# Synchronisation of the GPSIMD row gathers in the GRU, GCN and soft-attention phases

A Trainium2 kernel in raw Bass, reviewed for correctness before it was run.

## The reference

~~~python
import numpy as np
import jax
import jax.numpy as jnp
def _softmax(x, axis=-1):
    return jax.nn.softmax(x, axis=axis)
def _gelu(x):
    return jax.nn.gelu(x, approximate=True)
def _silu(x):
    return jax.nn.silu(x)
def _sigmoid(x):
    return jax.nn.sigmoid(x)
def _layernorm(x, axis=-1, eps=1e-05):
    m = jnp.mean(x, axis=axis, keepdims=True)
    v = jnp.var(x, axis=axis, keepdims=True)
    return (x - m) / jnp.sqrt(v + eps)
def _scatter_add(tgt, idx, src, axis=0):
    return tgt.at[idx].add(src)
def _segment_sum(src, seg, n):
    return jax.ops.segment_sum(src, seg, n)
kernel_name = 'mk_gnn_preln_d4_gnn_r8_dc490e'
def setup_inputs(seed: int=0):
    np.random.seed(seed)
    _w = jnp.asarray
    def _rec_inputs():
        import jax
        import jax.numpy as jnp
        _gk = jax.random.key(seed)
        x = -0.000202 + 1 * jax.random.normal(jax.random.fold_in(_gk, 1), (12500, 128), jnp.float32)
        src = jax.random.randint(jax.random.fold_in(_gk, 2), (200000,), 0, 12500, jnp.int32)
        dst = jax.random.randint(jax.random.fold_in(_gk, 3), (200000,), 0, 12500, jnp.int32)
        _o = jnp.argsort(dst, stable=True)
        src = src[_o]
        dst = dst[_o]
        edge_attr_64 = -8.16379e-05 + 0.999858 * jax.random.normal(jax.random.fold_in(_gk, 12), (200000, 64), jnp.float32)
        edge_type_50 = jax.random.randint(jax.random.fold_in(_gk, 14), (200000,), 0, 50, jnp.int32)
        edge_type_9 = jax.random.randint(jax.random.fold_in(_gk, 15), (200000,), 0, 9, jnp.int32)
        return (x, src, dst, edge_attr_64, edge_type_50, edge_type_9)
    x, src, dst, edge_attr_64, edge_type_50, edge_type_9 = _rec_inputs()
    def _L0_gnn_setup():
        import jax, jax.numpy as jnp
        import numpy as np
        NUM_EDGE_TYPES = 8
        HIDDEN = 128
        N_NODES = 6250
        N_EDGES = 75000
        def _gru_cell(x, h, W_ih, W_hh, b_ih, b_hh):
            H = h.shape[-1]
            gi = x @ W_ih.T + b_ih
            gh = h @ W_hh.T + b_hh
            i_r, i_z, i_n = (gi[:, :H], gi[:, H:2 * H], gi[:, 2 * H:])
            h_r, h_z, h_n = (gh[:, :H], gh[:, H:2 * H], gh[:, 2 * H:])
            r = jax.nn.sigmoid(i_r + h_r)
            z = jax.nn.sigmoid(i_z + h_z)
            n = jnp.tanh(i_n + r * h_n)
            return (1.0 - z) * n + z * h
        key = jax.random.key(seed)
        ks = jax.random.split(key, 10)
        H = HIDDEN
        h = jax.random.normal(ks[0], (N_NODES, H), dtype=jnp.float32)
        edge_index = jax.random.randint(ks[1], (2, N_EDGES), 0, N_NODES, dtype=jnp.int32)
        edge_type = jax.random.randint(ks[2], (N_EDGES,), 0, NUM_EDGE_TYPES + 1, dtype=jnp.int32)
        s = 1.0 / np.sqrt(H)
        W_msg = jax.random.uniform(ks[3], (H, H), jnp.float32, -s, s)
        b_msg = jax.random.uniform(ks[4], (H,), jnp.float32, -s, s)
        edge_embed = jax.random.normal(ks[5], (NUM_EDGE_TYPES + 1, H), dtype=jnp.float32)
        W_ih = jax.random.uniform(ks[6], (3 * H, H), jnp.float32, -s, s)
        W_hh = jax.random.uniform(ks[7], (3 * H, H), jnp.float32, -s, s)
        b_ih = jax.random.uniform(ks[8], (3 * H,), jnp.float32, -s, s)
        b_hh = jax.random.uniform(ks[9], (3 * H,), jnp.float32, -s, s)
        return {'h': h, 'edge_index': edge_index, 'edge_type': edge_type, 'num_nodes': N_NODES, 'W_msg': W_msg, 'b_msg': b_msg, 'edge_embed': edge_embed, 'W_ih': W_ih, 'W_hh': W_hh, 'b_ih': b_ih, 'b_hh': b_hh}
    _L0_gnn_all = _L0_gnn_setup()
    _L0_gnn_in = {k: v for k, v in _L0_gnn_all.items() if k in ('W_msg', 'b_msg', 'edge_embed', 'W_ih', 'W_hh', 'b_ih', 'b_hh')}
    del _L0_gnn_all
    def _L1_gnn_setup():
        import jax, jax.numpy as jnp
        import numpy as np
        N_NODES = 12500
        N_EDGES = 400000
        DIM = 128
        LN_EPS = 1e-05
        key = jax.random.key(seed)
        k1, k2, k3, k4 = jax.random.split(key, 4)
        x = jax.random.normal(k1, (N_NODES, DIM), dtype=jnp.float32)
        edge_index = jax.random.randint(k2, (2, N_EDGES), 0, N_NODES, dtype=jnp.int64)
        scale = 1.0 / np.sqrt(DIM)
        W = jax.random.uniform(k3, (DIM, DIM), minval=-scale, maxval=scale, dtype=jnp.float32)
        b = jax.random.uniform(k4, (DIM,), minval=-scale, maxval=scale, dtype=jnp.float32)
        gamma = jnp.ones((DIM,), dtype=jnp.float32)
        beta = jnp.zeros((DIM,), dtype=jnp.float32)
        return {'x': x, 'edge_index': edge_index, 'W': W, 'b': b, 'gamma': gamma, 'beta': beta}
    _L1_gnn_all = _L1_gnn_setup()
    _L1_gnn_in = {k: v for k, v in _L1_gnn_all.items() if k in ('W', 'b', 'gamma', 'beta')}
    del _L1_gnn_all
    def _L2_gnn_setup():
        import jax, jax.numpy as jnp
        import numpy as np
        N_ENT = 2048
        N_REL = 50
        D = 128
        B = 4
        E = 32768
        key = jax.random.key(seed)
        k1, k2, k3, k4, k5, k6 = jax.random.split(key, 6)
        x = jax.random.normal(k1, (N_ENT, D), dtype=jnp.float32)
        bases = jax.random.normal(k2, (B, D, D), dtype=jnp.float32) * 0.05
        comps = jax.random.normal(k3, (N_REL, B), dtype=jnp.float32)
        alpha = jax.random.normal(k4, (N_REL, 1), dtype=jnp.float32)
        edge_index = jax.random.randint(k5, (2, E), 0, N_ENT, dtype=jnp.int64)
        edge_type = jax.random.randint(k6, (E,), 0, N_REL, dtype=jnp.int64)
        return {'x': x, 'bases': bases, 'comps': comps, 'alpha': alpha, 'edge_index': edge_index, 'edge_type': edge_type}
    _L2_gnn_all = _L2_gnn_setup()
    _L2_gnn_in = {k: v for k, v in _L2_gnn_all.items() if k in ('bases', 'comps', 'alpha')}
    del _L2_gnn_all
    def _L3_gnn_setup():
        import jax, jax.numpy as jnp
        import numpy as np
        N_NODES = 12500
        N_EDGES = 200000
        NDIM_IN = 128
        EDIMS = 64
        NDIM_OUT = 128
        NUM_HEADS = 4
        HEAD_DIM = NDIM_OUT // NUM_HEADS
        key = jax.random.key(seed)
        ks = jax.random.split(key, 10)
        in_dim = NDIM_IN + EDIMS
        b1 = float(np.sqrt(6.0 / (in_dim + NDIM_OUT)))
        b2 = float(np.sqrt(6.0 / (NDIM_OUT + NDIM_OUT)))
        bav = float(np.sqrt(6.0 / (NUM_HEADS + HEAD_DIM)))
        return {'nfeats': jax.random.normal(ks[0], (N_NODES, NDIM_IN), dtype=jnp.float32), 'efeats': jax.random.normal(ks[1], (N_EDGES, EDIMS), dtype=jnp.float32), 'src': jax.random.randint(ks[2], (N_EDGES,), 0, N_NODES, dtype=jnp.int32), 'dst': jax.random.randint(ks[3], (N_EDGES,), 0, N_NODES, dtype=jnp.int32), 'W_proj_w': jax.random.uniform(ks[4], (NDIM_OUT, in_dim), jnp.float32, -b1, b1), 'W_proj_b': jnp.zeros((NDIM_OUT,), jnp.float32), 'attn_vec': jax.random.uniform(ks[5], (NUM_HEADS, HEAD_DIM), jnp.float32, -bav, bav), 'W_out_w': jax.random.uniform(ks[6], (NDIM_OUT, NDIM_OUT), jnp.float32, -b2, b2), 'W_out_b': jnp.zeros((NDIM_OUT,), jnp.float32), 'ln_gamma': jnp.ones((NDIM_OUT,), jnp.float32), 'ln_beta': jnp.zeros((NDIM_OUT,), jnp.float32)}
    _L3_gnn_all = _L3_gnn_setup()
    _L3_gnn_in = {k: v for k, v in _L3_gnn_all.items() if k in ('W_proj_w', 'W_proj_b', 'attn_vec', 'W_out_w', 'W_out_b', 'ln_gamma', 'ln_beta')}
    del _L3_gnn_all
    return {'x': x, 'src': src, 'dst': dst, 'edge_attr_64': edge_attr_64, 'edge_type_50': edge_type_50, 'edge_type_9': edge_type_9, 'L0_gnn_W_msg': _L0_gnn_in['W_msg'], 'L0_gnn_b_msg': _L0_gnn_in['b_msg'], 'L0_gnn_edge_embed': _L0_gnn_in['edge_embed'], 'L0_gnn_W_ih': _L0_gnn_in['W_ih'], 'L0_gnn_W_hh': _L0_gnn_in['W_hh'], 'L0_gnn_b_ih': _L0_gnn_in['b_ih'], 'L0_gnn_b_hh': _L0_gnn_in['b_hh'], 'L1_gnn_W': _L1_gnn_in['W'], 'L1_gnn_b': _L1_gnn_in['b'], 'L1_gnn_gamma': _L1_gnn_in['gamma'], 'L1_gnn_beta': _L1_gnn_in['beta'], 'L2_gnn_bases': _L2_gnn_in['bases'], 'L2_gnn_comps': _L2_gnn_in['comps'], 'L2_gnn_alpha': _L2_gnn_in['alpha'], 'L3_gnn_W_proj_w': _L3_gnn_in['W_proj_w'], 'L3_gnn_W_proj_b': _L3_gnn_in['W_proj_b'], 'L3_gnn_attn_vec': _L3_gnn_in['attn_vec'], 'L3_gnn_W_out_w': _L3_gnn_in['W_out_w'], 'L3_gnn_W_out_b': _L3_gnn_in['W_out_b'], 'L3_gnn_ln_gamma': _L3_gnn_in['ln_gamma'], 'L3_gnn_ln_beta': _L3_gnn_in['ln_beta']}
def reference(x, src, dst, edge_attr_64, edge_type_50, edge_type_9, L0_gnn_W_msg, L0_gnn_b_msg, L0_gnn_edge_embed, L0_gnn_W_ih, L0_gnn_W_hh, L0_gnn_b_ih, L0_gnn_b_hh, L1_gnn_W, L1_gnn_b, L1_gnn_gamma, L1_gnn_beta, L2_gnn_bases, L2_gnn_comps, L2_gnn_alpha, L3_gnn_W_proj_w, L3_gnn_W_proj_b, L3_gnn_attn_vec, L3_gnn_W_out_w, L3_gnn_W_out_b, L3_gnn_ln_gamma, L3_gnn_ln_beta):
    import jax
    import jax.numpy as jnp
    def _L0_gnn_ref(h, edge_index, edge_type, num_nodes, W_msg, b_msg, edge_embed, W_ih, W_hh, b_ih, b_hh):
        import jax, jax.numpy as jnp
        import numpy as np
        NUM_EDGE_TYPES = 8
        HIDDEN = 128
        N_NODES = 6250
        N_EDGES = 75000
        def _gru_cell(x, h, W_ih, W_hh, b_ih, b_hh):
            H = h.shape[-1]
            gi = x @ W_ih.T + b_ih
            gh = h @ W_hh.T + b_hh
            i_r, i_z, i_n = (gi[:, :H], gi[:, H:2 * H], gi[:, 2 * H:])
            h_r, h_z, h_n = (gh[:, :H], gh[:, H:2 * H], gh[:, 2 * H:])
            r = jax.nn.sigmoid(i_r + h_r)
            z = jax.nn.sigmoid(i_z + h_z)
            n = jnp.tanh(i_n + r * h_n)
            return (1.0 - z) * n + z * h
        src = edge_index[0]
        dst = edge_index[1]
        src_h = h[src] @ W_msg.T + b_msg
        emb = edge_embed[jnp.clip(edge_type, 0, NUM_EDGE_TYPES)]
        msg = src_h + emb
        messages = jax.ops.segment_sum(msg, dst, num_segments=num_nodes)
        h_new = _gru_cell(messages, h[:num_nodes], W_ih, W_hh, b_ih, b_hh)
        result = jnp.zeros_like(h).at[:num_nodes].set(h_new)
        return result
    def _L1_gnn_ref(x, edge_index, W, b, gamma, beta):
        import jax, jax.numpy as jnp
        import numpy as np
        N_NODES = 12500
        N_EDGES = 400000
        DIM = 128
        LN_EPS = 1e-05
        N = x.shape[0]
        loops = jnp.arange(N, dtype=edge_index.dtype)
        row = jnp.concatenate([edge_index[0], loops])
        col = jnp.concatenate([edge_index[1], loops])
        deg = jax.ops.segment_sum(jnp.ones_like(col, dtype=x.dtype), col, num_segments=N)
        deg_inv_sqrt = jnp.where(deg > 0, jax.lax.rsqrt(jnp.maximum(deg, 1.0)), 0.0)
        norm = deg_inv_sqrt[row] * deg_inv_sqrt[col]
        msg = norm[:, None] * x[row]
        agg = jax.ops.segment_sum(msg, col, num_segments=N)
        out = agg @ W.T + b
        mean = jnp.mean(out, axis=-1, keepdims=True)
        var = jnp.mean(jnp.square(out - mean), axis=-1, keepdims=True)
        out = (out - mean) * jax.lax.rsqrt(var + LN_EPS) * gamma + beta
        return out
    def _L2_gnn_ref(x, bases, comps, alpha, edge_index, edge_type):
        import jax, jax.numpy as jnp
        import numpy as np
        N_ENT = 2048
        N_REL = 50
        D = 128
        B = 4
        E = 32768
        n = x.shape[0]
        row, col = (edge_index[0], edge_index[1])
        ones = jnp.ones(row.shape, x.dtype)
        deg = jax.ops.segment_sum(ones, row, num_segments=n)
        deg_inv = jnp.where(deg > 0, jax.lax.rsqrt(jnp.maximum(deg, 1.0)), 0.0)
        norm = deg_inv[row] * deg_inv[col]
        h_j = x[col]
        c_e = comps[edge_type]
        hj_b = c_e[:, :, None] * h_j[:, None, :]
        msg = jnp.einsum('ebd,bdf->ef', hj_b, bases)
        msg = msg * alpha[edge_type] * norm[:, None]
        out = jax.ops.segment_sum(msg, row, num_segments=n)
        return out
    def _L3_gnn_ref(nfeats, efeats, src, dst, W_proj_w, W_proj_b, attn_vec, W_out_w, W_out_b, ln_gamma, ln_beta):
        import jax, jax.numpy as jnp
        import numpy as np
        N_NODES = 12500
        N_EDGES = 200000
        NDIM_IN = 128
        EDIMS = 64
        NDIM_OUT = 128
        NUM_HEADS = 4
        HEAD_DIM = NDIM_OUT // NUM_HEADS
        N = nfeats.shape[0]
        H, D = attn_vec.shape
        x = jnp.concatenate([nfeats[src], efeats], axis=1)
        x_proj = (x @ W_proj_w.T + W_proj_b).reshape(-1, H, D)
        e = jnp.sum(x_proj * attn_vec, axis=-1)
        emax = jax.ops.segment_max(e, dst, num_segments=N)
        ex = jnp.exp(e - emax[dst])
        denom = jax.ops.segment_sum(ex, dst, num_segments=N)
        alpha = ex / denom[dst]
        m = (x_proj * alpha[:, :, None]).reshape(-1, H * D)
        h_neigh = jax.ops.segment_sum(m, dst, num_segments=N)
        h = jax.nn.relu((h_neigh + nfeats) @ W_out_w.T + W_out_b)
        mu = jnp.mean(h, axis=-1, keepdims=True)
        var = jnp.mean((h - mu) ** 2, axis=-1, keepdims=True)
        return (h - mu) * jax.lax.rsqrt(var + 1e-05) * ln_gamma + ln_beta
    edge_index = jnp.stack([src, dst])
    h = jnp.maximum(_layernorm(x, axis=-1), 0.0)
    x = x + _L0_gnn_ref(h, edge_index, edge_type_9, 12500, L0_gnn_W_msg, L0_gnn_b_msg, L0_gnn_edge_embed, L0_gnn_W_ih, L0_gnn_W_hh, L0_gnn_b_ih, L0_gnn_b_hh)
    h = jnp.maximum(_layernorm(x, axis=-1), 0.0)
    x = x + _L1_gnn_ref(h, edge_index, L1_gnn_W, L1_gnn_b, L1_gnn_gamma, L1_gnn_beta)
    h = jnp.maximum(_layernorm(x, axis=-1), 0.0)
    x = x + _L2_gnn_ref(h, L2_gnn_bases, L2_gnn_comps, L2_gnn_alpha, edge_index, edge_type_50)
    h = jnp.maximum(_layernorm(x, axis=-1), 0.0)
    x = x + _L3_gnn_ref(h, edge_attr_64, src, dst, L3_gnn_W_proj_w, L3_gnn_W_proj_b, L3_gnn_attn_vec, L3_gnn_W_out_w, L3_gnn_W_out_b, L3_gnn_ln_gamma, L3_gnn_ln_beta)
    return x
_drawn_inputs = setup_inputs
def setup_inputs(seed=0):
    import zlib
    import numpy as np
    out = dict(_drawn_inputs(seed))
    spreads = {'L1_gnn_gamma': (1.0, 0.2),
     'L1_gnn_beta': (0.0, 0.1),
     'L3_gnn_W_proj_b': (0.0, 0.1),
     'L3_gnn_W_out_b': (0.0, 0.1),
     'L3_gnn_ln_gamma': (1.0, 0.2),
     'L3_gnn_ln_beta': (0.0, 0.1)}
    factors = {'L0_gnn_b_ih': 6.321, 'L0_gnn_b_hh': 7.879}
    for name, (base, spread) in spreads.items():
        noise = np.random.default_rng([zlib.crc32(name.encode()), seed]).standard_normal(out[name].shape)
        drawn = base * np.exp(spread * noise) if base else spread * noise
        out[name] = jnp.asarray(drawn.astype(out[name].dtype))
    for name, factor in factors.items():
        out[name] = (out[name] * factor).astype(out[name].dtype)
    return out
~~~

## The kernel before

This version passed the check below.

Parts that the change does not touch are left out, as marked.

~~~python
from contextlib import ExitStack
import concourse.bass as bass
from concourse import mybir
P = 128
F = 128
J = 4
GE = P * J
W = 64
U = 4
GB = 8
R = 8
LAG = 2
DEN = 32
IB = 4
SC = 8
AB = 2
B = 2 * SC
Q = 4
COPIES = 4
T9 = 9
T50 = 50
HEADS = 4
HD = F // HEADS
ED = 64
BASES = 4
IDS = 5
EPS = 1e-5
FAR = -1.0e6
BIG = 1.0e30
ALU = mybir.AluOpType
ACT = mybir.ActivationFunctionType
AX_X = mybir.AxisListType.X
# ... lines 33 to 56 left out
WEIGHTS = {
# ... lines 58 to 61 left out
EARLY = ("msg_wT", "ih_wT", "hh_wT", "gcn_wT", "bases", "gate_b", "gcn_b", "gcn_gamma", "gcn_beta", "embed_b", "ones", "node_wT", "proj_b")
# ... lines 63 to 75 left out
def setup_phase(nc, S, a, t):
    NB, NGP, NT, N, TR = S.NB, S.NGP, S.NT, S.N, S.NR // P
# ... lines 78 to 80 left out
    CHUNKS = 4
    cuts = [full_n * q // CHUNKS for q in range(CHUNKS + 1)]
    ends = cuts[:CHUNKS] + [TR]
    with ExitStack() as c:
        sb = lambda n, s, d=F32: c.enter_context(nc.sbuf_tensor(f"setup_{n}", s, d))
        sem = lambda n: c.enter_context(nc.semaphore(n))
# ... lines 87 to 106 left out
        ps_small = c.enter_context(nc.psum_tensor("ps_small", [P, 512], F32))
        ps_base = c.enter_context(nc.psum_tensor("ps_base", [P, 512], F32))
        ps_ones = c.enter_context(nc.psum_tensor("ps_ones", [P, 512], F32))
        ps_t = [c.enter_context(nc.psum_tensor(f"ps_t{k}", [P, J, P], F32)) for k in range(2)]
# ... lines 111 to 124 left out
        ps_w = [c.enter_context(nc.psum_tensor(f"w_ps{k}", [P, 512], F32)) for k in range(2)]
        ps_head = c.enter_context(nc.psum_tensor("w_ps_head", [P, 512], F32))
# ... lines 127 to 529 left out
def sum_gru_phase(nc, S, t):
    NGP, NR, PAIRS = S.NGP, S.NR, S.PAIRS
    both = t["big"]
    HI = S.NT
    with ExitStack() as c:
        sb = lambda n, s, d=F32: c.enter_context(nc.sbuf_tensor(f"L0_{n}", s, d))
        sem = lambda n: c.enter_context(nc.semaphore(f"L0_{n}"))
        ps = lambda n, s=[P, 512]: c.enter_context(nc.psum_tensor(f"L0_{n}", s, F32))
        slot = sb("slot", [P, R, J], I32)
        mark, drained = sb("mark", [1, 1]), sem("drained")
        rows = sb("rows", [P, R, J, F])
        onehot = sb("onehot", [P, U, J, W])
# ... lines 542 to 564 left out
        dv = sem("dv")
        CA, C, PADS = 6, 21, NR // P - 2 * PAIRS
        block = c.enter_context(nc.Block())
        @block.sync
        def _(sp):
            sp.dma_start(type9[:, :], t["T9"]).then_inc(prep, 16)
            full_n = S.N // P * P
            flat = lambda a: a[0:full_n, :].rearrange("(p n) f -> p (n f)", p=P)
            sp.dma_start(flat(t["X0"]), flat(t["x"])).then_inc(x_copied, 16)
            if full_n < S.N:
                sp.dma_start(t["X0"][full_n:S.N, :], t["x"][full_n:S.N, :]).then_inc(x_copied, 16)
            sp.wait_ge(start, 3)
            if S.N < 2 * PAIRS * P:
                sp.dma_start(t["X0"][S.N:2 * PAIRS * P, :], zeros[0:2 * PAIRS * P - S.N, 0:F]).then_inc(x_copied, 16)
            n = 0
            for k in range(COPIES):
                flat = t["scat"][k].rearrange("(p n) f -> p (n f)", p=P)
                for q in range(16):
                    sp.dma_start(flat[:, q * (S.NR // 16):(q + 1) * (S.NR // 16)], zeros[:, 0:S.NR // 16]).then_inc(cleared, 16)
                    n += 16
            none = zeros[:, 0:F].rearrange("p (n f) -> p n f", f=F)
            for q in range(PADS):
                sp.dma_start(tiles_of(t["H1"], 2 * PAIRS + q, 1), none).then_inc(h_out, 16)
                sp.dma_start(tiles_of(t["X1"], 2 * PAIRS + q, 1), none).then_inc(x_out, 16)
            sp.wait_ge(x_copied, 16 * (1 + (full_n < S.N) + (S.N < 2 * PAIRS * P)))
            def load_turning(m, groups):
                sp.wait_ge(turned, m + 1)
                sp.dma_start(h_a[:, :, :], tiles_of(t["H0"], m * 2, 2)).then_inc(h_in, 16)
            def load_mixing(m, groups):
                sp.wait_ge(dv, m * C + C)
                sp.nop(nofuse=True)
                sp.dma_start(h_b[:, :, :], tiles_of(t["H0"], m * 2, 2)).then_inc(b_in, 16)
                sp.dma_start(x_b[:, :, :], tiles_of(t["X0"], m * 2, 2)).then_inc(b_in, 16)
            def store_x(m, groups):
                sp.wait_ge(dv, m * C + C + 10)
                sp.nop(nofuse=True)
                sp.dma_start(tiles_of(t["X1"], m * 2, 2), x1[:, :, :]).then_inc(x_out, 16)
            def store_h(m, groups):
                sp.wait_ge(acted, m * CA + CA)
                sp.nop(nofuse=True)
                sp.dma_start(tiles_of(t["H1"], m * 2, 2), h1[:, :, :]).then_inc(h_out, 16)
            with_nodes(sp, S, t, [], [(0, load_turning), (4, load_mixing), (12, store_x), (14, store_h)])
            sp.wait_ge(cleared, n)
            sp.wait_ge(x_out, (PAIRS + PADS) * 16)
            sp.wait_ge(h_out, (PAIRS + PADS) * 16)
        @block.gpsimd
        def _(pool):
            def gather(i, r, w, s):
                k = s % R
                if empty(i, w, s):
                    return
                pool.wait_ge(idx_ready, r * GB + s + 1)
                pool.nop(nofuse=True)
                pool.memset(mark[:, :], 0.0).then_inc(drained, 1)
                pool.wait_ge(drained, r * GB + s + 1)
                pool.nop(nofuse=True)
                for j in range(J):
                    pool.indirect_dma_start(rows[:, k, j, :], None, t["H0"],
                                            bass.IndirectOffsetOnAxis(ap=slot[:, k, j:j + 1], axis=0)
                                            ).then_inc(gathered[k], 16)
            with_nodes(pool, S, t, [(0, gather)], [])
        @block.scalar
        def _(act):
            act.sem_inc(copied, 2)
            def give_indices(i, r, w, s):
                act.wait_ge(multiplied, r * GB + s + 1)
                act.activation(slot[:, s % R, :], t["src_i"][:, ds((i * GB + s) * J, J)], ACT.Copy).then_inc(idx_ready, 1)
            def stage_sums(m, groups):
                act.wait_ge(added, groups + 2)
                act.wait_ge(gated, m + 1)
                act.activation(sums[:, :, :], both[:, :, ds(m * (2 * P), 2 * P)], ACT.Copy).then_inc(staged, 1)
            def copy_turned(m, groups):
                act.wait_ge(turned, m + 2)
                act.wait_ge(gated, m + 1)
                act.activation(hT[:, :], ps_h[:, 0:2 * P], ACT.Copy).then_inc(copied, 1)
            def copy_message(m, groups):
                act.wait_ge(messaged, m + 1)
                act.activation(msgT[:, :], ps_msg[:, 0:2 * P], ACT.Copy).then_inc(copied, 1)
            def sigmoids(m, groups):
                act.wait_ge(dv, m * C + C + 2)
                act.activation(rz[:, :, :], gates[:, :, 0:2 * F], ACT.Sigmoid).then_inc(acted, 1)
            def tanhs(m, groups):
                act.wait_ge(dv, m * C + C + 4)
                act.activation(n_out[:, :, :], cand[:, :, :], ACT.Tanh).then_inc(acted, 1)
            def roots(m, groups):
                act.wait_ge(dv, m * C + C + 17)
                act.activation(var[:, :], var[:, :], ACT.Sqrt).then_inc(acted, 1)
                act.activation(deg[:, :], deg[:, :], ACT.Sqrt).then_inc(acted, 1)
            def normed(m, groups):
                act.wait_ge(dv, m * C + 2 * C)
                act.wait_ge(h_out, (m + PADS) * 16)
                for k in range(2):
                    act.activation(h1[:, k, :], x1[:, k, :], ACT.Relu, bias=mean[:, k:k + 1], scale=var[:, k:k + 1]).then_inc(acted, 1)
            with_nodes(act, S, t, [(R, give_indices)],
                       [(0, stage_sums), (1, copy_turned), (2, copy_message), (6, sigmoids), (8, tanhs), (11, roots), (13, normed)])
        @block.vector
        def _(v):
            v.memset(both[:, :, :], 0.0).then_inc(added, 1)
            for k in range(2):
                v.memset(ps_sum[k][:, :], 0.0).then_inc(counts, 1)
            v.memset(none[:, :], 0.0).then_inc(counts, 1)
            v.tensor_copy(ps_columns[:, 0:P], t["iota"][:, :]).then_inc(start, 1)
            v.memset(t["dinv_in"][:, :], 0.0).then_inc(start, 1)
            v.memset(zeros[:, :], 0.0).then_inc(start, 1)
            v.sem_inc(added, 1)
            v.sem_inc(dv, C)
            v.wait_ge(prep, 16)
            v.wait_ge(start, 3)
            def make_hots(i, r, w, s):
# ... lines 674 to 786 left out
def sum_gcn_phase(nc, S, t):
    NGP, NT, NR, PAIRS = S.NGP, S.NT, S.NR, S.PAIRS
    acc = t["big"]
    with ExitStack() as c:
        sb = lambda n, s, d=F32: c.enter_context(nc.sbuf_tensor(f"L1_{n}", s, d))
        sem = lambda n: c.enter_context(nc.semaphore(f"L1_{n}"))
        ps = lambda n: c.enter_context(nc.psum_tensor(f"L1_{n}", [P, 512], F32))
        slot = sb("slot", [P, R, J], I32)
        mark, drained = sb("mark", [1, 1]), sem("drained")
        rows = sb("rows", [P, R, J, F])
        onehot = sb("onehot", [P, U, J, W])
        src_f = sb("src_f", [P, NGP * J])
        before = sb("before", [P, P])
        trash = sb("trash", [P, 1])
        dup, off, idx = sb("dup", [P, NGP * J]), sb("off", [P, NGP * J]), sb("idx", [P, NGP * J], I32)
        id_rows = sb("id_rows", [IDS, GB // IB, IB, GE], BF16)
        types = sb("types", [T50, GB // IB, IB, GE], BF16)
        type_hot, coef = sb("type_hot", [T50, 2, GE], BF16), sb("coef", [3 * BASES, GB // IB, IB, GE], BF16)
        same, same_b = sb("same", [P, J, P]), sb("same_b", [P, J, P])
        ps_sum = [ps(f"sum{k}") for k in range(2)]
        ps_src, ps_coef, ps_columns = ps("ps_src"), ps("ps_coef"), ps("ps_columns")
        PREP = 12
        idx_ready, multiplied, made, added = sem("idx_ready"), sem("multiplied"), sem("made"), sem("added")
        gathered = [sem(f"gathered{k}") for k in range(R)]
        idx_out = sem("idx_out")
        consts, prep, spread, hot, coeffed, copied, dv = (
            sem(n) for n in ("consts", "prep", "spread", "hot", "coeffed", "copied", "dv"))
        ids_in, coef_out = [sem(f"ids_in{k}") for k in range(2)], [sem(f"coef_out{k}") for k in range(2)]
        h_n, x_n, aggs, x2, h2 = sb("h_n", [P, 2, F]), sb("x_n", [P, 2, F]), sb("aggs", [P, 2 * P]), sb("x2", [P, 2, F]), sb("h2", [P, 2, F])
        hT, prod, zeros = sb("hT", [P, 2 * P]), sb("prod", [P, 2, BASES * F]), sb("zeros", [P, 1, BASES * F])
        stats, mean, var, tmp, deg = sb("stats", [P, 2, 6]), sb("mean", [P, 2]), sb("var", [P, 2]), sb("tmp", [P, 2]), sb("deg", [P, NT])
        ps_a, ps_h2, ps_b = ps("ps_a"), ps("ps_h2"), ps("ps_b")
        h_in, x_out, hb_out, degrees = sem("h_in"), sem("x_out"), sem("hb_out"), sem("degrees")
        mixed, based, rooted, finished, node_dv = (sem(n) for n in ("mixed", "based", "rooted", "finished", "node_dv"))
        C, CF, PADS = 30, 5, NR // P - 2 * PAIRS
        block = c.enter_context(nc.Block())
        @block.sync
        def _(sp):
            sp.wait_ge(degrees, 2)
            for q in range(PADS):
                sp.dma_start(tiles_of(t["HB"], 2 * PAIRS + q, 1), zeros[:, :, :]).then_inc(hb_out, 16)
                sp.dma_start(tiles_of(t["X2"], 2 * PAIRS + q, 1), zeros[:, :, 0:F]).then_inc(x_out, 16)
            def load_ids(i, r, w, s):
                if s % IB == 0:
                    k = s // IB
                    sp.wait_ge(spread, r * GB + s + 1)
                    sp.wait_ge(hot, r * GB + s + 1)
                    sp.nop(nofuse=True)
                    sp.dma_start(types[:, k, :, :], bcast(t["rows"][ds(i * GB + s, IB), IDS - 1, :], 0, T50)).then_inc(ids_in[k], 16)
                    sp.dma_start(id_rows[:, k, :, :], t["rows"][ds(i * GB + s, IB), 0:IDS, :].rearrange("a m e -> m a e")
                                 ).then_inc(ids_in[k], 16)
            with_nodes(sp, S, t, [(0, load_ids)], [])
            sp.wait_ge(prep, PREP)
            sp.dma_start(t["IDX"], idx[:, :]).then_inc(idx_out, 16)
            sp.wait_ge(idx_out, 16)
        @block.gpsimd
        def _(pool):
            pool.memset(before[:, :], 1.0).then_inc(consts, 1)
            pool.wait_ge(consts, 1)
            pool.affine_select(out=before[:, :], in_=before[:, :], compare_op=ALU.is_gt, fill=0.0, base=0,
                               pattern=[[-1, P]], channel_multiplier=1).then_inc(consts, 1)
            def gather(i, r, w, s):
                k = s % R
                pool.wait_ge(idx_ready, r * GB + s + 1)
                pool.nop(nofuse=True)
                pool.memset(mark[:, :], 0.0).then_inc(drained, 1)
                pool.wait_ge(drained, r * GB + s + 1)
                pool.nop(nofuse=True)
                for j in range(J):
                    pool.indirect_dma_start(rows[:, k, j, :], None, t["H1"],
                                            bass.IndirectOffsetOnAxis(ap=slot[:, k, j:j + 1], axis=0)
                                            ).then_inc(gathered[k], 16)
            with_nodes(pool, S, t, [(0, gather)], [])
        @block.scalar
        def _(act):
            for k in range(2):
                act.dma_start(coef[:, k, 0, :], t["rows"][0, 0:1, :].broadcast_to([3 * BASES, GE])).then_inc(coef_out[k], 16)
            act.wait_ge(degrees, 3)
            act.activation(deg[:, :], deg[:, :], ACT.Sqrt).then_inc(degrees, 1)
            act.sem_inc(finished, CF)
            def give_indices(i, r, w, s):
                act.wait_ge(multiplied, r * GB + s + 1)
                act.activation(slot[:, s % R, :], t["src_i"][:, ds((i * GB + s) * J, J)], ACT.Copy).then_inc(idx_ready, 1)
            def store_coefficients(i, r, w, s):
                n, k = r * GB + s, s // IB
                act.wait_ge(coeffed, n + 3)
                if s % IB == 0:
                    act.wait_ge(coef_out[k], r * 16 + 16)
                act.activation(coef[:, k, s % IB, :], ps_coef[0:3 * BASES, :], ACT.Copy).then_inc(copied, 1)
                if s % IB == IB - 1:
                    act.wait_ge(copied, n + 2)
                    act.dma_start(t["rows"][ds(i * GB + (s - IB + 1), IB), IDS:, :].rearrange("a m e -> m a e"), coef[:, k, :, :]
                                  ).then_inc(coef_out[k], 16)
            def root_first(m, groups):
                act.wait_ge(node_dv, m * C + C + 12)
                act.activation(var[:, :], var[:, :], ACT.Sqrt).then_inc(rooted, 1)
            def root_second(m, groups):
                act.wait_ge(node_dv, m * C + C + 27)
                act.activation(var[:, :], var[:, :], ACT.Sqrt).then_inc(rooted, 1)
            def normed(m, groups):
                act.wait_ge(node_dv, m * C + 2 * C)
                act.wait_ge(based, m * 3 + 1)
                for k in range(2):
                    act.activation(h2[:, k, :], x2[:, k, :], ACT.Relu, bias=mean[:, k:k + 1], scale=var[:, k:k + 1]).then_inc(finished, 1)
            def copy_turned(m, groups):
                act.wait_ge(based, m * 3 + 4)
                act.activation(hT[:, :], ps_h2[:, 0:2 * P], ACT.Copy).then_inc(finished, 1)
            def copy_first(m, groups):
                act.wait_ge(based, m * 3 + 5)
                act.wait_ge(hb_out, (m + PADS) * 16)
                act.activation(prod[:, 0, :], ps_b[:, :], ACT.Copy).then_inc(finished, 1)
            def copy_second(m, groups):
                act.wait_ge(based, m * 3 + 6)
                act.activation(prod[:, 1, :], ps_b[:, :], ACT.Copy).then_inc(finished, 1)
            def load_nodes(m, groups):
                act.wait_ge(node_dv, m * C + 20)
                act.dma_start(h_n[:, :, :], tiles_of(t["H1"], m * 2, 2)).then_inc(h_in, 16)
                act.dma_start(x_n[:, :, :], tiles_of(t["X1"], m * 2, 2)).then_inc(h_in, 16)
            def store_x(m, groups):
                act.wait_ge(node_dv, m * C + C + 18)
                act.dma_start(tiles_of(t["X2"], m * 2, 2), x2[:, :, :]).then_inc(x_out, 16)
# ... lines 908 to 1015 left out
        def _(pe):
# ... lines 1017 to 1027 left out
            def find_coefficients(i, r, w, s):
                n = r * GB + s
                pe.wait_ge(hot, n + IB + 2)
                pe.wait_ge(copied, n + 1)
                pe.nop(nofuse=True)
                pe.matmul(ps_coef[0:3 * BASES, :], t["relation"][0:T50, :], type_hot[:, s % 2, :], start=True, stop=True).then_inc(coeffed, 1)
            def multiply(i, r, w, s):
# ... lines 1035 to 1065 left out
def relation_project_phase(nc, S, t):
    TURNS, WD, DEPTH, SLOTS = S.NTP // Q, F + HEADS, 3, 3
    extra = S.NR // P - S.NTP
    with ExitStack() as c:
        sb = lambda n, s, d=F32: c.enter_context(nc.sbuf_tensor(f"rel_{n}", s, d))
        sem = lambda n: c.enter_context(nc.semaphore(f"rel_{n}"))
        ps = lambda n, s: c.enter_context(nc.psum_tensor(f"rel_{n}", s, F32))
# ... lines 1073 to 1081 left out
        HALF, C, CA = COPIES // 2, 2 + 2 * Q + 7, Q + 2
        E = C + Q // 2 + 2
# ... lines 1084 to 1168 left out
def relation_phase(nc, S, t):
    NGP, R2, R4 = S.NGP, 2, 4
    ROWS = IDS + 3 * BASES
    real = S.NG
    with ExitStack() as c:
        sb = lambda n, s, d=F32: c.enter_context(nc.sbuf_tensor(f"msg_{n}", s, d))
        sem = lambda n: c.enter_context(nc.semaphore(f"msg_{n}"))
        ps = lambda n, s: c.enter_context(nc.psum_tensor(f"msg_{n}", s, F32))
# ... lines 1177 to 1209 left out
        def _(pool):
# ... lines 1211 to 1215 left out
            def scatter(i, r, w, s):
# ... lines 1217 to 1219 left out
                pool.wait_ge(out_copied, r * U + s + 1 + R2)
                pool.nop(nofuse=True)
                for j in range(J):
                    pool.wait_ge(landed[j], (r * U + s) * 16 + 32)
                    pool.nop(nofuse=True)
                    pool.indirect_dma_start(t["scat"][j], bass.IndirectOffsetOnAxis(ap=idx[:, k, j:j + 1], axis=0),
                                            out[:, k, j, :], None, compute_op=ALU.add).then_inc(landed[j], 16)
# ... lines 1227 to 1316 left out
def wide_logit_phase(nc, S, attr, t):
    full, rest = S.E // GE, S.E % GE
    CA = 7
    with ExitStack() as c:
        sb = lambda n, s, d=F32: c.enter_context(nc.sbuf_tensor(f"log_{n}", s, d))
        given = iter(t["sems"][0:20])
        sem = lambda n: next(given)
        ps = lambda n, s: c.enter_context(nc.psum_tensor(f"log_{n}", s, F32))
# ... lines 1325 to 1367 left out
        def _(pool):
            def gather(i, r, w, s):
                pool.wait_ge(idx_ready, r * U + s + 1)
                pool.nop(nofuse=True)
                for j in range(J):
                    pool.indirect_dma_start(rows[:, s, j, :], None, t["proj"],
# ... lines 1374 to 1480 left out
def wide_attention_phase(nc, S, t):
    H4 = J * HEADS
    with ExitStack() as c:
        sb = lambda n, s, d=F32: c.enter_context(nc.sbuf_tensor(f"att_{n}", s, d))
        given = iter(t["sems"][20:40])
        sem = lambda n: next(given)
        ps = lambda n: [c.enter_context(nc.psum_tensor(f"att_{n}{k}", [P, 512], F32)) for k in range(2)]
# ... lines 1488 to 1495 left out
        ps_most = c.enter_context(nc.psum_tensor("att_ps_most", [P, 512], F32))
        ps_sum = c.enter_context(nc.psum_tensor("att_ps_sum", [P, 512], F32))
# ... lines 1498 to 1505 left out
        def _(sp):
            edges = t["edges"].rearrange("(g p j) f -> g p (j f)", p=P, j=J)
            def load_most(i, r, w, s):
                at = window_start(sp, S, t, i * U + s, w)
                sp.wait_ge(turned, r * U + s + 1)
                sp.nop(nofuse=True)
                sp.dma_start(most[:, s, :], t["MX"][:, ds(at, W)]).then_inc(most_in[s], 16)
                sp.dma_start(dst_row[:, s, :], t["rows"][ds(i * U + s, 1), 0:2, :].rearrange("a m e -> (a m) e")).then_inc(most_in[s], 16)
            def load(i, r, w, s):
                sp.wait_ge(weighed, r * U + s + 1)
                sp.nop(nofuse=True)
                sp.dma_start(xe[:, s, :], edges[ds(i * U + s, 1), :, :].rearrange("a p d -> (a p) d")).then_inc(x_in[s], 16)
            wide_only(sp, S, t, lambda: None, (load, load_most))
# ... lines 1519 to 1589 left out
        def _(pe):
# ... lines 1591 to 1603 left out
            def turn_back(i, r, w, s):
                n = r * U + s
                pe.wait_ge(sum_copied, n + 3)
                pe.wait_ge(added, n * 2 + 4)
                pe.nop(nofuse=True)
                pe.transpose(ps_sum[:, 0:W], by_node[:, s % 2, 0:F], t["ident"][0:W, 0:W])
                pe.transpose(ps_sum[0:HEADS, W:2 * W], by_node[:, s % 2, F:F + HEADS], t["ident"][0:W, 0:W]).then_inc(turned_back, 1)
# ... lines 1611 to 1619 left out
            def turn_keys(i, r, w, s):
                n = r * U + s
                pe.wait_ge(most_in[s], r * 32 + 32)
                pe.wait_ge(keys_made, n + 2)
                pe.nop(nofuse=True)
                pe.transpose(ps_most[0:W, 0:HEADS], most[:, s, :], t["ident"][0:HEADS, 0:HEADS])
                pe.matmul(ps_dst[s % 2][0:W, :], t["select"][0:2, 0, 0:W], dst_row[:, s, :], start=True, stop=True).then_inc(turned, 1)
            wide_only(pe, S, t, before, (turn_keys, find_max, sums, turn_back))
def soft_phase(nc, S, attr, t, y):
    full, rest = S.E // GE, S.E % GE
    SH, FH = SC * HEADS, F + HEADS
    real = S.NG
    with ExitStack() as c:
        sb = lambda n, s, d=F32: c.enter_context(nc.sbuf_tensor(f"soft_{n}", s, d))
        given = iter(t["sems"])
        sem = lambda n: next(given)
        ps = lambda n: c.enter_context(nc.psum_tensor(f"soft_{n}", [P, 512], F32))
# ... lines 1637 to 1643 left out
        since = upto
        mark, drained = sb("mark", [1, 1]), sem("drained")
        start, drop, dropped = sb("start", [SH, 1]), sb("drop", [SH, 1]), sb("dropped", [SH, 1])
        line_from = sb("line_from", [1, SH])
# ... lines 1648 to 1667 left out
        C = 20
# ... lines 1669 to 1675 left out
                    sp.wait_ge(differed, i * 2 + k + 1)
                    sp.dma_start(breaks[:, k, 0:GE], bcast(t["breaks"][ds(i * B + s, SC), :], 0, HEADS)
                                 ).then_inc(breaks_in[k], 16)
            def load_attributes(i, s):
                if s % AB:
                    return
                k = s // AB % 2
                sp.wait_ge(at_turned, i * B + s + 1)
                if not isinstance(i, int) or i * B + s + AB <= full:
                    sp.dma_start(at_in[:, k, :, :], rows_of[ds(i * B + s, AB), :, :].rearrange("a p d -> p a d")).then_inc(attr_in[k], 16)
                    return
                n, m = i * B + s, rest // J
                parts = [(at_in[:, k, q, :], rows_of[n + q if n + q < full else 0]) for q in range(AB) if n + q != full or not rest]
                if n <= full < n + AB and rest:
                    parts.append((at_in[m:P, k, full - n, :], attr[0:(P - m) * J, :].rearrange("(p j) d -> p (j d)", j=J)))
                    parts.append((at_in[0:m, k, full - n, :], attr[full * GE:S.E, :].rearrange("(p j) d -> p (j d)", j=J)))
                for to, of in parts[:-1]:
                    sp.dma_start(to, of).then_inc(chain_in, 16)
                    others.append(to)
                    sp.wait_ge(chain_in, 16 + 16 * len(others))
                sp.dma_start(*parts[-1]).then_inc(attr_in[k], 16)
            others = []
            def before():
                sp.dma_start(chain_mask[:, :], t["chain"]).then_inc(chain_in, 16)
                sp.wait_ge(chain_in, 16)
                sp.wait_ge(consts, 6 + 1 + J)
            def load_hidden(m):
                sp.wait_ge(node_dv, m * C + 4)
                sp.dma_start(hT[:, :], t["H3T"][:, ds(m * (2 * P), 2 * P)]).then_inc(h_in, 16)
            def load_old(m):
                sp.wait_ge(node_dv, m * C + C)
                sp.dma_start(x3[:, :, :], tiles_of(t["X3"], m * 2, 2)).then_inc(x_in, 16)
            def store(m):
                sp.wait_ge(node_dv, m * C + 2 * C)
                if not isinstance(m, int) or 2 * m + 2 <= full_n:
                    sp.dma_start(tiles_of(y[0:full_n * P, :], m * 2, 2), res[:, :, :]).then_inc(y_out, 16)
                else:
                    if 2 * m < full_n:
                        sp.dma_start(y[2 * m * P:(2 * m + 1) * P, :], res[:, 0, :]).then_inc(y_out, 16)
                    if rest_n:
                        sp.dma_start(y[full_n * P:S.N, :], res[0:rest_n, full_n - 2 * m, :]).then_inc(y_out, 16)
            def after():
                sp.wait_ge(y_out, 16 * (full_n // 2 + full_n % 2 + bool(rest_n)))
            narrow_only(sp, S, t, before, [(20, load_attributes), (12, load_breaks)],
                        [(-4, load_hidden), (2, load_old), (10, store)], after)
        @block.gpsimd
        def _(pool):
            def gather(i, s):
                if isinstance(i, int) and i * B + s >= real:
                    return
                pool.wait_ge(idx_ready, i * B + s + 1)
                pool.wait_ge(x_made, i * B + s + 1 + B - SC)
                pool.nop(nofuse=True)
                pool.memset(mark[:, :], 0.0).then_inc(drained, 1)
                pool.wait_ge(drained, i * B + s + 1)
                pool.nop(nofuse=True)
                for j in range(J):
                    pool.indirect_dma_start(rows[:, s % SC, j, :], None, t["proj"],
                                            bass.IndirectOffsetOnAxis(ap=slot[:, s, j:j + 1], axis=0)
                                            ).then_inc(gathered[s % SC], 16)
            narrow_only(pool, S, t, lambda: None, [(0, gather)])
        @block.scalar
        def _(act):
            def before():
                act.sem_inc(exped, 3)
                act.sem_inc(at_copied, 1)
                act.sem_inc(weight_copied, 1)
            def copy_attributes(i, s):
                n, k = i * B + s, s % 2
                act.wait_ge(at_turned, n + AB + 2)
                act.wait_ge(projected, n + 1)
                act.activation(atT[:, k, :], ps_at[:, k * J * ED:(k + 1) * J * ED], ACT.Copy).then_inc(at_copied, 1)
            def give_indices(i, s):
                act.wait_ge(x_made, i * B + s + 1)
                act.activation(slot[:, s, :], t["src_i"][:, ds((i * B + s) * J, J)], ACT.Copy).then_inc(idx_ready, 1)
            def gather_keys(i, s):
                if s % SC == SC - 1:
                    n, k = i * 2 + s // SC, s // SC
                    act.wait_ge(x_made, i * B + s + 1 + B)
                    act.wait_ge(keys_turned, n + 1)
                    act.activation(keys[:, :, :, :].rearrange("p j h g -> p g j h"), x[:, k * SC:(k + 1) * SC, :, F:FH], ACT.Copy).then_inc(keyed, 1)
            def exps(i, s):
                if s % SC == SC - 1:
                    n = i * 2 + s // SC
                    act.wait_ge(differed, n + 3)
                    act.wait_ge(turned_back, n + 1)
                    act.activation(dropped[:, :], drop[:, :], ACT.Exp).then_inc(exped, 1)
                    act.activation(weightT[:, :], diff[:, :], ACT.Exp).then_inc(exped, 1)
                    act.wait_ge(exped, n * 3 + 5)
                    act.activation(by_group[:, :], of_group[:, :], ACT.Copy, scale=dropped[:, 0:1]).then_inc(exped, 1)
            def copy_weights(i, s):
                if s % SC == SC - 1:
                    n, k = i * 2 + s // SC, s // SC
                    act.wait_ge(turned_back, n + 2)
                    act.wait_ge(summed, n * SC + SC)
                    act.wait_ge(added, n * SC + SC)
                    act.activation(weight[:, k, :, :, :].rearrange("p j h g -> p (j h g)"), ps_weight[k][:, 0:J * SH], ACT.Copy)
                    act.activation(factor[:, k, :, :].rearrange("p a g -> p (a g)"), ps_weight[k][:, J * SH:J * SH + 2 * SC],
                                   ACT.Copy).then_inc(weight_copied, 1)
            def clip(m):
                act.wait_ge(node_dv, m * C + C + 5)
                act.activation(res[:, :, :], res[:, :, :], ACT.Relu).then_inc(rooted, 1)
            def root(m):
                act.wait_ge(node_dv, m * C + C + 14)
                act.activation(var[:, :], var[:, :], ACT.Sqrt).then_inc(rooted, 1)
            narrow_only(act, S, t, before, [(24, give_indices), (16, copy_attributes), (13, gather_keys), (10, exps), (9, copy_weights)],
                        [(5, clip), (7, root)])
        @block.tensor
        def _(pe):
# ... lines 1785 to 1817 left out
            def turn_line(i, s):
                if s % SC == SC - 1:
                    pe.wait_ge(scanned, i * 2 + s // SC + 1)
                    pe.wait_ge(weighed, i * B + s // SC * SC + SC)
                    pe.nop(nofuse=True)
                    pe.transpose(ps_weight[s // SC][0:1, 256:256 + SH], upto[:, GE - 1:GE], t["ident"][0:SH, 0:SH]).then_inc(line_turned, 1)
            def turn_start(i, s):
                if s % SC == SC - 1:
                    pe.wait_ge(lined, i * 2 + s // SC + 1)
                    pe.nop(nofuse=True)
                    pe.transpose(ps_weight[s // SC][0:SH, 384:385], line_from[:, :], t["ident"][0:1, 0:1]).then_inc(started, 1)
            def turn_weights(i, s):
                if s % SC == SC - 1:
                    n, k = i * 2 + s // SC, s // SC
                    pe.wait_ge(exped, n * 3 + 6)
                    pe.nop(nofuse=True)
                    for j in range(J):
                        pe.transpose(ps_weight[k][:, j * SH:(j + 1) * SH], weightT[:, :].rearrange("q (p j) -> q j p", j=J)[:, j, :],
# ... lines 1836 to 1861 left out
        def _(v):
            CH = 6
# ... lines 1864 to 1986 left out
def output_phase(nc, S, t, y):
    TURNS = S.NTP // Q
    full, rest = S.N // P, S.N % P
    acc, den = t["big"][:, 0, :], t["big"][:, 1, :]
    with ExitStack() as c:
        sb = lambda n, s, d=F32: c.enter_context(nc.sbuf_tensor(f"out_{n}", s, d))
        sem = lambda n: c.enter_context(nc.semaphore(f"out_{n}"))
        ps = lambda n, s: c.enter_context(nc.psum_tensor(f"out_{n}", s, F32))
# ... lines 1995 to 2005 left out
        def _(sp):
            wide = sp.value_load(t["wide"][0:1, 0:1], min_val=0, max_val=1)
            with sp.If(wide > 0):
                with sp.Fori(0, TURNS) as i:
                    sp.wait_ge(dv, i * C + C)
                    sp.nop(nofuse=True)
                    sp.dma_start(hT[:, :], t["H3T"][:, ds(i * (Q * P), Q * P)]).then_inc(h_in, 16)
                    sp.wait_ge(dv, i * C + 2 * C)
                    sp.wait_ge(h_in, i * 32 + 16)
                    sp.nop(nofuse=True)
                    sp.dma_start(acc[:, ds(i * (Q * F), Q * F)].rearrange("p (n f) -> p n f", f=F), tiles_of(t["X3"], i * Q, Q)
                                 ).then_inc(h_in, 16)
                    sp.wait_ge(h_in, i * 32 + 32)
                    sp.nop(nofuse=True)
                sp.wait_ge(dv2, TURNS * C2 + C2)
                sp.dma_start(y[0:full * P, :].rearrange("(n p) f -> p n f", p=P), res[:, 0:full, :]).then_inc(stored, 16)
# ... lines 2022 to 2090 left out
NAMES = ["x", "src", "dst", "edge_attr_64", "edge_type_50", "edge_type_9", "L0_gnn_W_msg", "L0_gnn_b_msg",
# ... lines 2092 to 2095 left out
def build_program(nc, a, out, kind="Internal"):
    S = Shapes(a["x"].shape[0], a["src"].shape[0])
    dram = lambda n, s, d=F32: nc.dram_tensor(n, s, d, kind=kind).ap()
# ... lines 2099 to 2115 left out
    with ExitStack() as c:
        sb = lambda n, s, d=F32: c.enter_context(nc.sbuf_tensor(n, s, d))
# ... lines 2118 to 2127 left out
        t["sems"] = [c.enter_context(nc.semaphore(f"edges{k}")) for k in range(41)]
# ... lines 2129 to 2132 left out
        own = lambda n, s, d=F32: early.enter_context(nc.sbuf_tensor(n, s, d))
# ... lines 2134 to 2142 left out
        with nc.sbuf_tensor("sums_a", [P, 2, S.NR], F32) as t["big"]:
            sum_gru_phase(nc, S, t)
        with nc.sbuf_tensor("sums_c", [P, S.NR], F32) as big:
# ... lines 2146 to 2150 left out
        with nc.sbuf_tensor("sums_b", [P, 2, S.NR], F32) as t["big"]:
            with nc.sbuf_tensor("logits", [P, S.NGP * J * HEADS], F32) as t["logits"]:
# ... lines 2153 to 2157 left out
def kernel(**inputs):
# ... lines 2159 to 2164 left out
    for name in NAMES:
        a = _np.ascontiguousarray(inputs[name])
        arrays[f"in_{name}_dram"] = a
        args[name] = nc.dram_tensor(f"in_{name}_dram", a.shape, _mybir.dt.from_np(a.dtype), kind="ExternalInput").ap()
    out = nc.dram_tensor("out_0_dram", args["x"].shape, F32, kind="ExternalOutput").ap()
# ... lines 2170 to 2173 left out
~~~

## The change

The GPSIMD engine gathers node rows for each group of 512 edges with four indirect DMAs, and keeps a one-element `mark` memset and the `drained` semaphore as a per-group progress marker. This version places the wait on `drained` ahead of the marker memset in `sum_gru_phase`, `sum_gcn_phase` and `soft_phase`, so that the marker write itself is guarded. It also drops the extra wait and nop between the marker and the DMAs, which shortens the issue path of each group.

~~~diff
--- before.py
+++ after.py
@@ -614,11 +614,10 @@
                 if empty(i, w, s):
                     return
                 pool.wait_ge(idx_ready, r * GB + s + 1)
                 pool.nop(nofuse=True)
+                pool.wait_ge(drained, r * GB + s + 1)
                 pool.memset(mark[:, :], 0.0).then_inc(drained, 1)
-                pool.wait_ge(drained, r * GB + s + 1)
-                pool.nop(nofuse=True)
                 for j in range(J):
                     pool.indirect_dma_start(rows[:, k, j, :], None, t["H0"],
                                             bass.IndirectOffsetOnAxis(ap=slot[:, k, j:j + 1], axis=0)
                                             ).then_inc(gathered[k], 16)
@@ -848,11 +847,10 @@
             def gather(i, r, w, s):
                 k = s % R
                 pool.wait_ge(idx_ready, r * GB + s + 1)
                 pool.nop(nofuse=True)
+                pool.wait_ge(drained, r * GB + s + 1)
                 pool.memset(mark[:, :], 0.0).then_inc(drained, 1)
-                pool.wait_ge(drained, r * GB + s + 1)
-                pool.nop(nofuse=True)
                 for j in range(J):
                     pool.indirect_dma_start(rows[:, k, j, :], None, t["H1"],
                                             bass.IndirectOffsetOnAxis(ap=slot[:, k, j:j + 1], axis=0)
                                             ).then_inc(gathered[k], 16)
@@ -1725,11 +1723,10 @@
                     return
                 pool.wait_ge(idx_ready, i * B + s + 1)
                 pool.wait_ge(x_made, i * B + s + 1 + B - SC)
                 pool.nop(nofuse=True)
+                pool.wait_ge(drained, i * B + s + 1)
                 pool.memset(mark[:, :], 0.0).then_inc(drained, 1)
-                pool.wait_ge(drained, i * B + s + 1)
-                pool.nop(nofuse=True)
                 for j in range(J):
                     pool.indirect_dma_start(rows[:, s % SC, j, :], None, t["proj"],
                                             bass.IndirectOffsetOnAxis(ap=slot[:, s, j:j + 1], axis=0)
                                             ).then_inc(gathered[s % SC], 16)
~~~

## The check

The check is the build for the chip, then a run in the instruction-level simulator with its race detector on. The run must end, and the outputs must be finite and agree with the reference within bounds. The ways it can end:

A. it passes
B. a data race: two accesses to the same memory (SBUF, PSUM or DRAM) that nothing orders, a PSUM bank conflict among them
C. a semaphore race: a wait that different increments can meet, or an increment or clear that is not ordered with a wait and can change what the wait sees
D. deadlock or hang: instructions wait on each other for ever, whether the build finds the cycle, the simulator stops, or the run times out
E. NaN or inf turns up in an output or on the way
F. wrong values: finite, but they differ from the reference by more than the check allows
G. a read of memory that was never written or still holds another tile's data, or an access out of bounds
H. the build refuses the kernel: no space, an operand or instruction that the hardware rules do not allow, or a check of the builder such as low-precision accumulation
I. the chip stops the program with an error

## The review, before the run

The change touches only three `gather` functions. DMA operands, slots, offsets, shapes, dtypes and arithmetic are identical, so the review rests on semaphores and on reuse of `mark`, `slot` and `rows`.

**`drained`, first group (least trusted).** Each phase takes a semaphore with `sem("drained")`. The only increment shown is `pool.memset(mark[:, :], 0.0).then_inc(drained, 1)`, one per group. The old order was memset, then `pool.wait_ge(drained, r * GB + s + 1)`. For group n the memset raised the count from n to n+1, and the wait asked for n+1.

The new order is wait, then memset, with the threshold unchanged. At r = 0, s = 0 in `sum_gru_phase`:
- The count is 0.
- The wait asks for 1.
- The only instruction that can make it 1 is the memset behind that wait on the same in-order GPSIMD stream.

It makes no difference whether the wait is a separate instruction or rides on the memset, because the increment fires only on completion. Later groups would have the same shortfall of one: before group n's memset the count is n, while the wait wants n+1.

**Could an initial credit save it?** Other pipelined waits in the file are credited openly: `act.sem_inc(copied, 2)`, `v.sem_inc(dv, C)`, `act.sem_inc(finished, CF)`. The visible GPSIMD blocks have no `sem_inc(drained, ...)`, and the diff adds none. A credit in the omitted lines is unlikely. With one, the old wait for n+1 would have been met before the memset finished. A threshold of `r * GB + s` would have matched the new order.

**Could r start below zero?** `idx_ready` is waited on with the same `r * GB + s + 1`, and `give_indices` raises it once per group. The numbering therefore starts with threshold 1 for the first group.

**Spread of the stall.** No indirect DMA of the GRU phase is issued, so `gathered[0]` stays 0. The PE cannot multiply group 0, `multiplied` stops advancing, and `give_indices` runs out after its lead of R = 8. Node work and the final waits on `x_out` and `h_out` never complete. Nothing outside GPSIMD can break the cycle. `sum_gcn_phase` and `soft_phase` have the same fault but are not reached.

**Skipped groups.** `empty(...)` returns before both the wait and the increment, as it did before. It cannot skip group 0, which holds real edges.

**Race if the wait were satisfied.** The memset would no longer be complete before the DMAs, so earlier Pool work would not be drained before new descriptors. That weakens the ordering around `rows[:, k]` and `slot[:, k]`, but the stall comes first. `mark` is read by nobody and written only by GPSIMD.

**Semaphore race.** `drained` has one incrementing engine and one waiting engine, with monotone thresholds. No other increment can meet the wait.

**Build legality.** A wait followed by an instruction that increments the same semaphore already occurs in `pool.wait_ge(consts, 1)` with `affine_select(...).then_inc(consts, 1)`. The builder accepts the form. No allocation changes.

**Uninitialised reads, NaN, values.** `setup_phase` is untouched and runs first. `rows` of the GRU phase is never consumed, because the PE waits on `gathered`. No output is reached.

Chances: A 2%, B 2%, C 1%, D 93%, E 0.5%, F 0.5%, G 0.5%, H 0.5%, I 0%.

Forecast: D.

## The result

The version deadlocked.

~~~text
DeadlockException: Deadlock detected!
simulate(): machine quiescent with 50 timeline(s) still parked — deadlock:
  core 0 I-1115: parked on SemWait { wait: SyncWait { sync_type: semaphore, id: 160, ant_name: Some("L0_drained"), wait_mode: sem_ge_reg, wait_value: None, wait_reg: Some("Pool_tmp_1110") }, receive_overhead_ns: 35 }
  core 0 I-1117: parked on DeviceAcquire { device: Engine { engine: Pool, component: WAIT_STAGE }, role: OTHER, parts: DeviceParts { mask: 65535, mode: 0 } }
  core 0 I-1455: parked on SemWait { wait: SyncWait { sync_type: semaphore, id: 162, ant_name: Some("L0_multiplied"), wait_mode: sem_ge_imm, wait_value: Some(9), wait_reg: None }, receive_overhead_ns: 8 }
  core 0 I-1457: parked on DeviceAcquire { device: Engine { engine: Activation, component: WAIT_STAGE }, role: OTHER, parts: DeviceParts { mask: 65535, mode: 0 } }
  core 0 I-1459: parked on DeviceAcquire { device: Engine { engine: Activation, component: WAIT_STAGE }, role: OTHER, parts: DeviceParts { mask: 65535, mode: 0 } }
  core 0 I-1461: parked on DeviceAcquire { device: Engine { engine: Activation, component: WAIT_STAGE }, role: OTHER, parts: DeviceParts { mask: 65535, mode: 0 } }
  core 0 I-1463: parked on DeviceAcquire { device: Engine { engine: Activation, component: WAIT_STAGE }, role: OTHER, parts: DeviceParts { mask: 65535, mode: 0 } }
  core 0 I-1465: parked on DeviceAcquire { device: Engine { engine: Activation, component: WAIT_STAGE }, role: OTHER, parts: DeviceParts { mask: 65535, mode: 0 } }
  core 0 I-1467: parked on DeviceAcquire { device: Engine { engine: Activation, component: WAIT_STAGE }, role: OTHER, parts: DeviceParts { mask: 65535, mode: 0 } }
  core 0 I-1469: parked on DeviceAcquire { device: Engine { engine: Activation, component: WAIT_STAGE }, role: OTHER, parts: DeviceParts { mask: 65535, mode: 0 } }
  core 0 I-1471: parked on DeviceAcquire { device: Engine { engine: Activation, component: WAIT_STAGE }, role: OTHER, parts: DeviceParts { mask: 65535, mode: 0 } }
  core 0 I-1479: parked on DeviceAcquire { device: Engine { engine: Activation, component: ISSUE_QUEUE }, role: OTHER, parts: DeviceParts { mask: 65535, mode: 0 } }
  core 0 I-20688: parked on SemWait { wait: SyncWait { sync_type: semaphore, id: 182, ant_name: Some("L0_turned"), wait_mode: sem_ge_reg, wait_value: None, wait_reg: Some("SP_tmp_847") }, receive_overhead_ns: 0 }
  core 0 I-2136: parked on SemWait { wait: SyncWait { sync_type: semaphore, id: 162, ant_name: Some("L0_multiplied"), wait_mo
~~~

## The repair

A later version passed the same check. Against the failing version:

~~~diff
--- before.py
+++ after.py
@@ -608,25 +608,26 @@
             sp.wait_ge(x_out, (PAIRS + PADS) * 16)
             sp.wait_ge(h_out, (PAIRS + PADS) * 16)
         @block.gpsimd
         def _(pool):
             def gather(i, r, w, s):
                 k = s % R
                 if empty(i, w, s):
                     return
                 pool.wait_ge(idx_ready, r * GB + s + 1)
+                pool.wait_ge(drained, r * GB + s + 1)
                 pool.nop(nofuse=True)
-                pool.wait_ge(drained, r * GB + s + 1)
                 pool.memset(mark[:, :], 0.0).then_inc(drained, 1)
                 for j in range(J):
                     pool.indirect_dma_start(rows[:, k, j, :], None, t["H0"],
                                             bass.IndirectOffsetOnAxis(ap=slot[:, k, j:j + 1], axis=0)
                                             ).then_inc(gathered[k], 16)
+            pool.sem_inc(drained, 1)
             with_nodes(pool, S, t, [(0, gather)], [])
         @block.scalar
         def _(act):
             act.sem_inc(copied, 2)
             def give_indices(i, r, w, s):
                 act.wait_ge(multiplied, r * GB + s + 1)
                 act.activation(slot[:, s % R, :], t["src_i"][:, ds((i * GB + s) * J, J)], ACT.Copy).then_inc(idx_ready, 1)
             def stage_sums(m, groups):
                 act.wait_ge(added, groups + 2)
@@ -841,25 +842,26 @@
         @block.gpsimd
         def _(pool):
             pool.memset(before[:, :], 1.0).then_inc(consts, 1)
             pool.wait_ge(consts, 1)
             pool.affine_select(out=before[:, :], in_=before[:, :], compare_op=ALU.is_gt, fill=0.0, base=0,
                                pattern=[[-1, P]], channel_multiplier=1).then_inc(consts, 1)
             def gather(i, r, w, s):
                 k = s % R
                 pool.wait_ge(idx_ready, r * GB + s + 1)
+                pool.wait_ge(drained, r * GB + s + 1)
                 pool.nop(nofuse=True)
-                pool.wait_ge(drained, r * GB + s + 1)
                 pool.memset(mark[:, :], 0.0).then_inc(drained, 1)
                 for j in range(J):
                     pool.indirect_dma_start(rows[:, k, j, :], None, t["H1"],
                                             bass.IndirectOffsetOnAxis(ap=slot[:, k, j:j + 1], axis=0)
                                             ).then_inc(gathered[k], 16)
+            pool.sem_inc(drained, 1)
             with_nodes(pool, S, t, [(0, gather)], [])
         @block.scalar
         def _(act):
             for k in range(2):
                 act.dma_start(coef[:, k, 0, :], t["rows"][0, 0:1, :].broadcast_to([3 * BASES, GE])).then_inc(coef_out[k], 16)
             act.wait_ge(degrees, 3)
             act.activation(deg[:, :], deg[:, :], ACT.Sqrt).then_inc(degrees, 1)
             act.sem_inc(finished, CF)
             def give_indices(i, r, w, s):
@@ -1717,25 +1719,26 @@
             narrow_only(sp, S, t, before, [(20, load_attributes), (12, load_breaks)],
                         [(-4, load_hidden), (2, load_old), (10, store)], after)
         @block.gpsimd
         def _(pool):
             def gather(i, s):
                 if isinstance(i, int) and i * B + s >= real:
                     return
                 pool.wait_ge(idx_ready, i * B + s + 1)
                 pool.wait_ge(x_made, i * B + s + 1 + B - SC)
+                pool.wait_ge(drained, i * B + s + 1)
                 pool.nop(nofuse=True)
-                pool.wait_ge(drained, i * B + s + 1)
                 pool.memset(mark[:, :], 0.0).then_inc(drained, 1)
                 for j in range(J):
                     pool.indirect_dma_start(rows[:, s % SC, j, :], None, t["proj"],
                                             bass.IndirectOffsetOnAxis(ap=slot[:, s, j:j + 1], axis=0)
                                             ).then_inc(gathered[s % SC], 16)
+            pool.sem_inc(drained, 1)
             narrow_only(pool, S, t, lambda: None, [(0, gather)])
         @block.scalar
         def _(act):
             def before():
                 act.sem_inc(exped, 3)
                 act.sem_inc(at_copied, 1)
                 act.sem_inc(weight_copied, 1)
             def copy_attributes(i, s):
                 n, k = i * B + s, s % 2
~~~

## Which parts matter

Each of these was run through the same check:

- the repair without its part at lines 617 to 618 (from `pool.nop(nofuse=True)`) of the failing version: passed the check
- the repair without its part at lines 850 to 851 (from `pool.nop(nofuse=True)`) of the failing version: passed the check
- the repair without its part at lines 1726 to 1727 (from `pool.nop(nofuse=True)`) of the failing version: passed the check
- only the part of the repair at lines 617 to 618 (from `pool.nop(nofuse=True)`) of the failing version: deadlocked, as before
- only the part of the repair at lines 624 to 624 (from `with_nodes(pool, S, t, [(0, gather)], [])`) of the failing version: deadlocked, as before
- only the part of the repair at lines 850 to 851 (from `pool.nop(nofuse=True)`) of the failing version: deadlocked, as before

## Why

**The fault.** The change moved the wait on `drained` ahead of the only visible instruction that raises it and kept the threshold. In the failing version the code order in `gather` is:

- `pool.wait_ge(drained, r * GB + s + 1)`
- `pool.memset(mark[:, :], 0.0).then_inc(drained, 1)`
- the four `pool.indirect_dma_start(...)` calls

The waiter comes first and the holder of the increment comes second, on the same GPSIMD stream. The Trainium skill's page on PSUM says that this engine's queue is strict FIFO, so the memset cannot overtake the wait.

**The arithmetic.** Each group adds one. Before the memset of group n the count is n, and the wait asks for n + 1. For the first group the count is 0 and the wait wants 1. In the passing version the memset came first, so the count reached n + 1 on its completion.

**The message.** The first parked line shows Pool waiting on `L0_drained`. The wait on `idx_ready` stands before it in the code and had therefore been met. A later Pool instruction, I-1117, is held at `WAIT_STAGE` behind it. The threshold is in a register and is not printed, so the first group is the arithmetic's answer, not the log's.

The other lines shown in full are consistent with this. With no gathers, `give_indices` on Activation stops at `L0_multiplied` with `wait_value: Some(9)`. Nine is `r * GB + s + 1` at r = 1, s = 0, just past a lead of `R = 8`. SP is parked on `L0_turned`.

**The repair.** `pool.sem_inc(drained, 1)`, once before the loop in each of the three phases, gives the count a start of 1. Group n then finds n + 1 as soon as the memsets of the n earlier groups are complete. The wait now orders each marker write after the previous one. This cures the deadlock, because the wait can be met.

The other parts swap `pool.nop(nofuse=True)` with the wait. The repair without the swap at any one of the three places passed, so no single swap is needed. The swap alone, at 617 to 618 or at 850 to 851, still deadlocked. Leaving out all three swaps together is not run, but the arithmetic does not depend on them.

The credit at line 624 alone also deadlocked. The likely reason is that `sum_gcn_phase` and `soft_phase` have the same shortfall of one and still lacked their credits. The semaphore of that second stall is not printed. Removing one credit from the full repair is not run.

Lowering each threshold by one, to `r * GB + s` and `i * B + s`, would be equal in arithmetic to the credit; not run.

**What stays open.** The repair does not restore the old order. In the passing original each group's DMAs were issued after its own marker memset had completed. In the repaired version the wait on `drained` covers the memsets of the earlier groups and no longer the group's own. The check accepts that. Whether the stronger order was needed for something outside the check is not shown.

## On a chip

It would hang a chip too: the wait and the increment that would meet it stand on one in-order stream, so GPSIMD would never issue its first gather. This rests on the code's arithmetic and on the Trainium skill's page on debugging hangs, which lists unsatisfiable semaphore waits as a usual cause of kernel-level hangs; no chip run is shown.

## The review in hindsight

The forecast of D was right, and for the right reason. The deciding step was to set the count against the threshold under the new order: "before group n's memset the count is n, while the wait wants n+1". The check for an initial credit in the omitted lines made the main way out unlikely, and it used the old order as evidence: with a credit, the old wait "would have been met before the memset finished". The predicted spread also fits the log, where Activation is parked on `L0_multiplied` for 9, just past the lead of 8 groups.

The paragraph headed "Race if the wait were satisfied" was right that the order is weaker, and the later run adds to it. It said the new order "weakens the ordering around `rows[:, k]` and `slot[:, k]`". The repaired version keeps that order, with the memset followed directly by the DMAs, and passes with the race detector on. The other waits in `gather`, on `idx_ready` and in `soft_phase` also on `x_made`, are unchanged; whether they cover those buffers decides if the weaker order matters, and the review did not go into that.

## What to carry to other kernels

When a wait moves from after its increment to before it on the same engine, recompute the first trip: with the old threshold and no credit, the count falls short by what one trip adds (one here). Also ask what the old wait ordered: once moved, and with the count made up, it no longer holds the instructions behind it until this trip's increment, and any of them that needed that must be ordered in another way. Look for that credit next to the loop, as with other pipelined waits in the file such as `act.sem_inc(copied, 2)`. When the same edit is made in several phases, check every copy: here crediting the GRU phase alone still deadlocked.
